# A change to a kernel

A Trainium2 kernel in raw Bass. Each change is traced through the code before it is run; then its result is given, and at the end why.

## The inputs

From the reference program:

~~~python
kernel_name = 'mk_cond_seq_d4_seqx_r4_2608f1'
~~~

The reference program's inputs, by name, type and shape:

~~~text
x: float32 [32, 64, 256]
cond_1024: float32 [32, 256]
mask_BxS_bf0: bool [32, 64]
L0_cond_w_adaln1: float32 [512, 256]
L0_cond_b_adaln1: float32 [512]
L0_cond_w_adaln2: float32 [512, 256]
L0_cond_b_adaln2: float32 [512]
L0_cond_wq: float32 [256, 256]
L0_cond_bq: float32 [256]
L0_cond_wk: float32 [256, 256]
L0_cond_bk: float32 [256]
L0_cond_wv: float32 [256, 256]
L0_cond_bv: float32 [256]
L0_cond_wo: float32 [256, 256]
L0_cond_bo: float32 [256]
L0_cond_w1: float32 [1024, 256]
L0_cond_b1: float32 [1024]
L0_cond_w2: float32 [256, 1024]
L0_cond_b2: float32 [256]
L1_cond_norm1_w: float32 [256]
L1_cond_norm1_b: float32 [256]
L1_cond_norm2_w: float32 [256]
L1_cond_norm2_b: float32 [256]
L1_cond_adaln1_W: float32 [256, 768]
L1_cond_adaln1_b: float32 [768]
L1_cond_adaln2_W: float32 [256, 768]
L1_cond_adaln2_b: float32 [768]
L1_cond_in_proj_W: float32 [256, 1024]
L1_cond_conv_w: float32 [512, 1, 4]
L1_cond_conv_b: float32 [512]
L1_cond_x_proj_W: float32 [512, 80]
L1_cond_dt_proj_W: float32 [16, 512]
L1_cond_dt_proj_b: float32 [512]
L1_cond_A_log: float32 [512, 32]
L1_cond_Dp: float32 [512]
L1_cond_out_proj_W: float32 [512, 256]
L1_cond_w1: float32 [256, 384]
L1_cond_w2: float32 [256, 384]
L1_cond_w3: float32 [384, 256]
L2_cond_Wqkv: float32 [256, 768]
L2_cond_Wproj: float32 [256, 256]
L2_cond_bproj: float32 [256]
L2_cond_W1: float32 [256, 1024]
L2_cond_b1: float32 [1024]
L2_cond_W2: float32 [1024, 256]
L2_cond_b2: float32 [256]
L2_cond_g1: float32 [256]
L2_cond_be1: float32 [256]
L2_cond_g2: float32 [256]
L2_cond_be2: float32 [256]
L2_cond_Wada: float32 [256, 1536]
L2_cond_bada: float32 [1536]
L3_cond_adaln_mamba_w: float32 [256, 768]
L3_cond_adaln_mamba_b: float32 [768]
L3_cond_adaln_mlp_w: float32 [256, 768]
L3_cond_adaln_mlp_b: float32 [768]
L3_cond_mlp_w1: float32 [256, 512]
L3_cond_mlp_w2: float32 [256, 512]
L3_cond_mlp_w3: float32 [512, 256]
L3_cond_fwd_in_w: float32 [256, 1024]
L3_cond_fwd_xproj_w: float32 [512, 640]
L3_cond_fwd_dt_bias: float32 [512]
L3_cond_fwd_A_log: float32 [512, 64]
L3_cond_fwd_D: float32 [512]
L3_cond_fwd_out_w: float32 [512, 256]
L3_cond_bwd_in_w: float32 [256, 1024]
L3_cond_bwd_xproj_w: float32 [512, 640]
L3_cond_bwd_dt_bias: float32 [512]
L3_cond_bwd_A_log: float32 [512, 64]
L3_cond_bwd_D: float32 [512]
L3_cond_bwd_out_w: float32 [512, 256]
~~~

## The kernel

This version passes the check below. Parts that the changes do not touch are left out, as marked.

~~~python
import itertools
from contextlib import ExitStack
import numpy as np
import concourse.bass as bass
from concourse import mybir
P = 128
D = 256
KC = D // P
BATCH, SEQ = 32, 64
TOKENS = BATCH * SEQ
T = 512
NBLK = TOKENS // T
BB = T // SEQ
# ... lines 14 to 18 left out
DI = 512
DC = DI // P
SCALED = 3
# ... lines 22 to 38 left out
VCONV = _at
NVEC = _at + 16
# ... lines 41 to 54 left out
SCALE, SHIFT, GATE = range(3)
# ... lines 56 to 61 left out
RUNS = 2 * NBLK
HIDDEN1 = 3
LOOKAHEAD = 3
RING = 4
DECAYS = {1: 6, 3: 7}
# ... lines 67 to 72 stand in the diff
    return 2 <= r < RUNS and r % 2 == 0
def pipe_jobs3(r):
    run, head = 0 <= r < RUNS, r < RUNS - 1
    jobs = []
    if r >= 3 and r % 2:
        jobs += [("down1", DC, 3)]
# ... lines 79 to 104 left out
def pipe_jobs1(r):
    head, tail = r < RUNS - 1, r >= 2 and r % 2 == 0
    first, gated = r % 2 == 1 and head, r >= 3 and r % 2 == 1 or r == RUNS
    norms = tail or r % 2 == 1 and r > 0
    jobs = []
# ... lines 110 to 115 left out
    if r == RUNS:
        jobs += [("var", KC, 10)]
    if gated:
        jobs += [(f"gate{j}", KC, 3) for j in range(HIDDEN1)]
    if r < RUNS and norms:
        jobs += [("var", KC, 3 if tail or gated and not first else 16)]
# ... lines 122 to 128 stand in the diff
    if gated:
        jobs += [("down0", HIDDEN1, 3), ("down1", HIDDEN1, 8)]
    elif head and r % 2:
        jobs[-1] = ("dt3", 1, 12)
    if 0 <= r and r % 2 == 0 and head:
        jobs += [(f"z{j}", KC, 3) for j in range(DC)]
# ... lines 135 to 137 left out
class Plan:
# ... lines 139 to 147 left out
    def read(self, name, later):
        return self.piece(name, self.at[name][1] - 1) + later
class Pipe:
    def __init__(self, states, together, jobs, stride, starts):
        self.states, self.together, self.jobs = states, together, jobs
# ... lines 153 to 160 left out
PIPES = {1: Pipe(32, 2, pipe_jobs1, 1, lambda r: 2 if r % 2 else 12 if r >= 2 else 28),
         3: Pipe(64, 1, pipe_jobs3, 2, lambda r: 2 if r >= 3 and r % 2 else 13 if r >= 1 else 3)}
SKIPS = (17, 19, 21, 23)
def pipe_steps1():
    pe, act, dve, pool = [], [], [], []
    for r in range(-1, RUNS + 1):
        head, tail = r < RUNS - 1, r >= 2 and r % 2 == 0
        first, gated = r % 2 == 1 and head, r >= 3 and r % 2 == 1 or r == RUNS
# ... lines 169 to 186 left out
        ups = [f"up{j}" for j in range(HIDDEN1)] if gated else []
        if gated:
            a += [f"gate{j}" for j in range(HIDDEN1)] + ([] if first else ["silu_g"])
        if not first:
            v += ups
# ... lines 192 to 201 stand in the diff
            g += ["product0", "product1"]
        if gated:
            v += ["down0", "end0", "down1", "end1"]
        if 0 <= r and r % 2 == 0 and head:
# ... lines 206 to 216 left out
        run, head = 0 <= r < RUNS, r < RUNS - 1
# ... lines 218 to 336 left out
def build(nc, a, out, c_rows):
# ... lines 338 to 341 left out
    with ctx:
# ... lines 343 to 347 left out
        MOD = sb("modulation", [P, len(SITES), 3, KC, BATCH])
        VEC = sb("vectors", [P, NVEC])
# ... lines 350 to 362 left out
        WC = sb("weights_c", [P, 15360])
        WORK = sb("work", [P, 21504])
        PS = ctx.enter_context(nc.psum_tensor("psum", [P, 8, T], f32))
        def region(base, at, *dims):
            n = int(np.prod(dims))
            v = base[:, at:at + n]
            if len(dims) == 1:
                return v
            names = "abcd"[:len(dims)]
            return v.rearrange(f"p ({' '.join(names)}) -> p {' '.join(names)}",
                               **{k: s for k, s in zip(names[1:], dims[1:])})
# ... lines 374 to 379 left out
        S = region(WORK, 14336, PAIRS, HEADS, SEQ)
# ... lines 381 to 392 left out
        Z1, XS1, XC1 = (region(WORK, o, DC, T) for o in (1024, 3072, 5120))
        SOFT1 = region(WORK, 19456, DC, T)
        YT1 = lambda r: region(WORK, 19456, TT, DI) if r < RUNS else region(WC, 6720, TT, DI)
        SG1 = lambda r: region(WORK, 19456, HIDDEN1, T) if r < RUNS else region(WC, 6720, HIDDEN1, T)
        GLU1 = lambda r: region(WORK, 9216, HIDDEN1, T) if r < RUNS else region(WC, 13824, HIDDEN1, T)
        XDBL = region(WC, 6208, T)
        A1 = region(WC, 15168, DC, 32)
# ... lines 400 to 406 stand in the diff
                    ring=[region(WORK, 11264 + 2048 * i, 2, T, 2) for i in range(RING)],
                    c=region(WA, 0, 2, 2, T), xs=XS1, soft=lambda r: SOFT1)}
        H3 = region(WA, 2048, KC, T)
        Z3, XS3 = region(WORK, 1024, DC, T), region(WORK, 3072, DC, T)
        SPENT = MOD[:, :, :, :, :].rearrange("p s k c b -> p (s k c b)")
        DA3 = [region(WORK, 14336 + o, T) for o in (0, 512, 1024, 1536)] + [region(WC, 5632, T), region(WC, 6144, T)]
# ... lines 413 to 418 left out
        BCROW = region(WC, 14848, T)
        HALF = [slice(0, T // 2), slice(T // 2, T)]
        XC_L, SQ_L, RSTD_L = region(WORK, 5120, KC, T), region(WORK, 6144, KC, T), region(WORK, 7168, T)
        SG_L, GLU_L = region(WORK, 9216, DC, T), region(WORK, 11264, DC, T)
# ... lines 423 to 429 stand in the diff
            diagonal=region(WORK, 20992, 2, 2, P),
            decay=DA3,
            b=[region(WORK, 20480 + 256 * i, TT, 64) for i in range(2)],
            ring=[region(WORK, 16384, 2, T, 2), region(WORK, 18432, 2, T, 2),
                  region(WC, 9728, 2, T, 2), region(WC, 11776, 2, T, 2)],
# ... lines 435 to 447 left out
        W1 = dict(inp=region(WC, 0, KC, 2 * DI), bc=region(WC, 2048, DC, 80), dt=region(WC, 2368, DI),
# ... lines 449 to 498 left out
        def _(sp):
# ... lines 500 to 531 left out
            sp.dma_start(squares.rearrange("t (a n) c -> t a (n c)", n=TT),
                         NIL.unsqueeze(1).broadcast_to([P, most // TT, T])).then_inc(dma_nil, 16)
# ... lines 534 to 541 left out
            def c_row(l, r, rows):
                sp.wait_ge(pipe[l]["act"].semaphore, pipe[l]["act"].lead(f"bc@{r - 1}"))
                sp.dma_start(c_rows[r % 2, 0:PIPES[l].states, :], rows).then_inc(crow_out[l], 16)
# ... lines 545 to 582 left out
            sp.wait_ge(scan_sems[1]["prod_ready"], RUNS * PIPES[1].states)
# ... lines 584 to 646 left out
        def _(pe):
            def pipeline(l):
                pl, st, ss, buf = PIPES[l], pipe[l], scan_sems[l], AHEAD[l]
                mine = st["pe"]
                pe.wait_ge(dma_w[l], 16 * NW[l])
                def made(engine, name):
                    pe.wait_ge(st[engine].semaphore, st[engine].lead(name))
# ... lines 654 to 667 left out
                    def product(name, readers, weights, moving, ready=None, rows=P):
                        bank = next(banks)
                        for k in range(len(moving)):
                            yield plan.piece(name, k)
                            if k == 0:
                                claim(bank, *readers)
                            if ready:
                                ready(k)
                            last = nc.tensor.matmul(PS[0:rows, bank, :], weights[k], moving[k],
                                                    start=(k == 0), stop=(k == len(moving) - 1))
                        last.then_inc(mine.sem(f"{name}@{r}"), 1)
# ... lines 679 to 688 left out
                def chunk(w, j):
                    return [w[:, k, j * P:(j + 1) * P] for k in range(w.shape[1])]
                def tail(r, product, turn, by, yt, w, loaded=None):
# ... lines 692 to 694 left out
                    def gated(k):
# ... lines 696 to 715 left out
                def beside1(r):
                    product, turn, by = jobs_of(r)
                    head, ends = r < RUNS - 1, r >= 2 and r % 2 == 0
                    norm1, gated = r % 2 == 1 and head, r >= 3 and r % 2 == 1 or r == RUNS
# ... lines 720 to 745 left out
                    def up():
                        for j in range(HIDDEN1):
                            yield from product(f"up{j}", [by("dve", f"up{j}")], chunk(WM1["w2"], j), h2)
                    if gated and not norm1:
# ... lines 750 to 756 stand in the diff
                            yield from up()
                    if head:
                        for j in range(DC):
                            yield from product(f"dt{j}", [by("dve", f"dt{j}")], [W1["dt"][0:32, j * P:(j + 1) * P]],
                                               [XDBL[0:32, :]], first(lambda: made("act", f"bc@{r}")))
# ... lines 762 to 881 left out
                def scan_input(q):
# ... lines 883 to 885 left out
                    if j == 0:
                        if n == 0:
                            made("dve", f"dtx3@{r - 1}")
                        pe.wait_ge(ss["scaled_ready"], s + 1)
                        if n >= 2 * MADE_HERE and n % 2 == 0:
                            pe.wait_ge(diagonal_loaded[l][n // 2 % 2],
                                       16 * (r * (pl.states // 4 - MADE_HERE // 2) + n // 4 - MADE_HERE // 2 + 1))
# ... lines 893 to 900 stand in the diff
                    for t in range(scaled):
                        last = nc.tensor.transpose(PS[:, bank, t * P:(t + 1) * P],
                                                   buf["scaled"][s % INPUTS][t][:, j * P:(j + 1) * P], IDENT[:, :])
                    last.then_inc(ss["input_ready"], 1)
                def add_up(s, i):
# ... lines 906 to 910 left out
                    if i == 0:
                        pe.wait_ge(ss["prod_ready"], s + 1)
# ... lines 913 to 918 left out
                    if i == TT - 1:
                        last.then_inc(ss["sum_done"], 1)
                def add_skip(r, i):
# ... lines 922 to 928 left out
                    if i == TT - 1:
                        last.then_inc(ss["skip_added"], 1)
# ... lines 931 to 954 left out
            def attention(l, following, preceding=None):
                st = steps[l]
                mine = st["pe"]
                def made(engine, name):
                    pe.wait_ge(st[engine].semaphore, st[engine].lead(name))
                reader = {}
                def claim(bank, *readers):
                    for semaphore, count in reader.get(bank, ()):
# ... lines 963 to 981 left out
                for i in range(-1 if l == 0 else 0, NBLK + 1):
                    now, mlp, nxt = 0 <= i < NBLK, i >= 1, i < NBLK
                    def by(engine, name):
                        return st[engine].semaphore, st[engine].lead(f"{name}@{i}")
                    def ahead(second, last):
                        name = second if l == 0 else last
                        while i == NBLK and name and pipe[l + 1]["pe"].next < pipe[l + 1]["pe"].place[f"{name}@-1"]:
                            next(following)
# ... lines 990 to 992 left out
                    def product(name, bank, reads, weights, moving, ready=None):
                        claim(bank, reads)
                        for k in range(len(moving)):
                            if ready:
                                ready(k)
                            last = nc.tensor.matmul(PS[:, bank, :], weights[k], moving[k],
                                                    start=(k == 0), stop=(k == len(moving) - 1))
                        last.then_inc(mine.sem(f"{name}@{i}"), 1)
# ... lines 1001 to 1184 left out
        def _(act):
# ... lines 1186 to 1193 left out
            def pipeline(l):
                pl, st, ss, buf = PIPES[l], pipe[l], scan_sems[l], AHEAD[l]
                mine = st["act"]
                def made(engine, name):
                    act.wait_ge(st[engine].semaphore, st[engine].lead(name))
# ... lines 1199 to 1202 left out
                def copy_sums(r, yt, done):
                    yield 6
                    made("pe", f"dtx3@{r - 2}")
                    act.wait_ge(ss["sum_done"], r * pl.states)
# ... lines 1207 to 1213 left out
                def deviation(r, plan, rstd, done):
                    yield plan.read("var", 2)
                    made("pe", f"var@{r}")
                    f(rstd, rstd, ACT.Ln, bias=EPSC[:, 0:1]).then_inc(done("var"), 1)
# ... lines 1218 to 1232 left out
                def scaled_inputs(r, plan, bank, done):
                    for t in (0, 1):
                        yield plan.read(f"dtx{t}", 2)
                        made("pe", f"dtx{t}@{r}")
                        f(buf["dtx"][(r + 1) % 2][:, t, :], bank[f"dtx{t}"], ACT.Copy).then_inc(done(f"dtx{t}"), 1)
                def beside1(r):
                    plan, bank, done = jobs_of(r)
                    head, ends = r < RUNS - 1, r >= 2 and r % 2 == 0
                    norm1, gated = r % 2 == 1 and head, r >= 3 and r % 2 == 1 or r == RUNS
                    norms = ends or r % 2 == 1 and r > 0
                    def silu_x(at, source, ready):
                        yield at
                        ready()
                        tables(SILU)
                        if gated and r < RUNS:
                            made("act", f"gate2@{r}")
# ... lines 1249 to 1256 stand in the diff
                        far, near = TAP1[:, j % 2, 0, :], TAP1[:, j % 2, 1, :]
                        f(far, bank[f"in{j}"], ACT.Copy).then_inc(done(f"raw{j}"), 1)
                        made("act", f"raw{j}@{r}")
                        at = VCONV + j * 4
                        f(near, far, ACT.Copy, scale=VEC[:, at + 1:at + 2]).then_inc(done(f"near{j}"), 1)
                        made("act", f"near{j}@{r}")
                        f(far, far, ACT.Copy, scale=VEC[:, at:at + 1]).then_inc(done(f"far{j}"), 1)
                    def low_rank():
                        yield plan.read("bc", 2)
                        made("pe", f"bc@{r}")
                        if r >= 0:
                            act.wait_ge(crow_out[1], 16 * (r + 1))
# ... lines 1269 to 1275 stand in the diff
                        yield from copy_sums(r, YT1(r), done)
                    if head and r % 2 == 0:
                        yield from silu_x(25, XC1, added)
                    if norms:
# ... lines 1280 to 1284 left out
                    if gated:
                        for j in range(HIDDEN1):
                            yield plan.read(f"gate{j}", 2)
                            made("pe", f"gate{j}@{r}")
                            f(SG1(r)[:, j, :], bank[f"gate{j}"], ACT.Copy).then_inc(done(f"gate{j}"), 1)
                        if not norm1:
                            yield from gate(r, SG1(r), plan.read("gate2", 4), "gate2", "silu_g", done)
# ... lines 1292 to 1300 stand in the diff
                    if 0 <= r and r % 2 == 0 and head:
                        yield from gate(r, Z1, plan.read("z3", 5), "z3", "silu_z", done, "dve")
                    if head:
                        yield plan.read("bt", 2)
# ... lines 1305 to 1312 left out
                def beside3(r):
# ... lines 1314 to 1331 left out
                    if closes(r):
                        made("act", f"gate3@{r}")
                        f(SG3, SG3, ACT.Silu).then_inc(done("silu_g"), 1)
                    if head:
                        made("dve", f"in3@{r}")
                        f(XS3, XS3, ACT.Silu).then_inc(done("silu_x"), 1)
# ... lines 1338 to 1341 left out
                    if head:
# ... lines 1343 to 1347 left out
                        f(BCROW, bank["bc"], ACT.Copy).then_inc(done("bc"), 1)
# ... lines 1349 to 1356 left out
                def finish():
                    def done(name):
                        return mine.sem(name)
                    def bank_pair(first):
                        return PS[:, first:first + 2, :].rearrange("p b (j n) -> p (b j) n", n=T // 2)
                    act.wait_ge(ss["sum_done"], RUNS * pl.states)
# ... lines 1363 to 1367 left out
                    for i in range(2):
                        made("pe", f"var_{i}")
                        f(RSTD_L[:, HALF[i]], PS[:, 4 + i, 0:T // 2], ACT.Ln, bias=EPSC[:, 0:1]).then_inc(done(f"var_{i}"), 1)
# ... lines 1371 to 1376 left out
                def decay_of(q):
# ... lines 1378 to 1384 left out
                    if q >= DECAYS[l]:
                        act.wait_ge(ss["state_ready"], q - DECAYS[l] + 1)
# ... lines 1387 to 1389 left out
                    f(seqs[:, :, lo:lo + SEQ - 1], dts[:, :, lo:lo + SEQ - 1], ACT.Exp,
                      scale=rate).then_inc(ss["decay_ready"], 1)
                def scale_input(s, t):
                    r, n = divmod(s, pl.states)
                    if t == 0 and s >= INPUTS:
                        act.wait_ge(ss["input_ready"], (s - INPUTS + 1) * DC)
                    if n == 0:
                        if t == 0:
                            made("act", f"dtx1@{r - 1}")
                        if t == 2:
                            made("dve", f"dtx2@{r - 1}")
# ... lines 1401 to 1407 stand in the diff
                    if t < scaled:
                        last = f(buf["scaled"][s % INPUTS][t], buf["dtx"][r % 2][:, t, :], ACT.Copy, scale=weight)
                        if t == scaled - 1 and loaded:
                            last.then_inc(ss["scaled_ready"], 1)
                    elif not loaded:
                        f(buf["diagonal"][:, s // 2 % 2, s % 2, :], IDENT[:, :], ACT.Copy,
                          scale=weight).then_inc(ss["scaled_ready"], 1)
# ... lines 1415 to 1435 left out
            def attention(l, following, preceding=None):
# ... lines 1437 to 1439 left out
                for i in range(-1 if l == 0 else 0, NBLK + 1):
                    now, mlp, nxt = 0 <= i < NBLK, i >= 1, i < NBLK
                    def made(engine, name):
                        act.wait_ge(st[engine].semaphore, st[engine].lead(f"{name}@{i}"))
                    def done(name):
                        return mine.sem(f"{name}@{i}")
                    def ahead(second, last):
                        name = second if l == 0 else last
                        while i == NBLK and name and pipe[l + 1]["act"].next < pipe[l + 1]["act"].place[f"{name}@-1"]:
                            next(following)
# ... lines 1450 to 1452 left out
                    def project(name, dst, bank):
                        for c in range(KC):
                            made("pe", f"{name}{c}")
                            f(dst[:, c, :], PS[:, bank + c, :], ACT.Identity,
                              bias=vec(cfg["b" + name], c)).then_inc(done(f"{name}{c}"), 1)
# ... lines 1458 to 1460 left out
                    def rsqrt(name, bank, rstd):
                        made("pe", f"{name}_var")
                        f(rstd, PS[:, bank, :], ACT.Ln, bias=EPSC[:, 0:1]).then_inc(done(f"{name}_var"), 1)
# ... lines 1464 to 1485 left out
                    def gelus(*chunks):
                        tables(GELU)
                        for j in chunks:
                            made("pe", f"up{j}")
                            f(G[l][:, j, :], PS[:, (6, 7, 5)[j % 3], :], ACT.Gelu,
                              bias=vec(cfg["b1"], j)).then_inc(done(f"gelu{j}"), 1)
# ... lines 1492 to 1551 left out
        def _(dve):
# ... lines 1553 to 1557 left out
            def pipeline(l):
                pl, st, ss, buf = PIPES[l], pipe[l], scan_sems[l], AHEAD[l]
                mine = st["dve"]
                def made(engine, name):
                    dve.wait_ge(st[engine].semaphore, st[engine].lead(name))
# ... lines 1563 to 1566 left out
                def by_sequence(ap):
                    return ap.rearrange("p (b s) -> p b s", s=SEQ)
                def zero_first(q):
                    col = SEQ - 1 if q // pl.steps % 2 else 0
                    v.memset(by_sequence(buf["decay"][q % DECAYS[l]])[:, :, col:col + 1], 0.0).then_inc(ss["zeroed"], 1)
                def gated(r, plan, bank, done, name, total, c, b, site):
# ... lines 1573 to 1576 left out
                    v.tensor_tensor(product, product, gate, ALU.mult).then_inc(done(name), 1)
# ... lines 1578 to 1580 left out
                def tail(r, plan, bank, done, yt, z, z_made, b, between=()):
                    yield 9
                    made("pe", f"dtx3@{r - 2}")
                    dve.wait_ge(ss["sum_done"], r * pl.states)
# ... lines 1585 to 1588 left out
                    for i in range(TT):
# ... lines 1590 to 1594 left out
                        v.tensor_tensor(paired(YG, i), bank[f"ytb{i}"].rearrange("p (t j) -> p j t", j=2),
                                        paired(z, i), ALU.mult).then_inc(done(f"ytb{i}"), 1)
# ... lines 1597 to 1604 left out
                def normed(r, plan, bank, done):
# ... lines 1606 to 1608 left out
                    v.tensor_tensor(XC, XC, bank["var"].unsqueeze(1).broadcast_to([P, KC, T]),
                                    ALU.mult).then_inc(done("normed"), 1)
# ... lines 1611 to 1616 left out
                def scaled_inputs(r, plan, bank, done):
                    for t in (2, 3):
                        yield plan.read(f"dtx{t}", 3)
                        made("pe", f"dtx{t}@{r}")
# ... lines 1621 to 1648 stand in the diff
                    norm1, mlp = r % 2 == 1 and head, r >= 3 and r % 2 == 1 or r == RUNS
                    norms = ends or r % 2 == 1 and r > 0
                    nb = (r + 1) // 2 % NBLK if r % 2 else r // 2 - 1
                    if ends:
# ... lines 1653 to 1659 left out
                    if mlp:
                        for j in range(HIDDEN1):
# ... lines 1662 to 1664 left out
                            v.tensor_tensor(GLU1(r)[:, j, :], SG1(r)[:, j, :], bank[f"up{j}"],
                                            ALU.mult).then_inc(done(f"up{j}"), 1)
# ... lines 1667 to 1680 left out
                def beside3(r):
# ... lines 1682 to 1715 left out
                    if closes(r):
                        for j in range(DC):
# ... lines 1718 to 1720 left out
                            v.tensor_tensor(GLU3[:, j, :], SG3[:, j, :], bank[f"up{j}"],
                                            ALU.mult).then_inc(done(f"up{j}"), 1)
# ... lines 1723 to 1729 left out
                def finish():
                    b = NBLK - 1
                    def done(name):
                        return mine.sem(name)
# ... lines 1734 to 1737 left out
                    def residual(name, total, i, bank, site):
# ... lines 1739 to 1742 left out
                        v.tensor_tensor(product, product, gate, ALU.mult).then_inc(done(f"{name}_{i}"), 1)
                        made("dve", f"{name}_{i}")
                        x = X[:, :, b * T + i * T // 2:b * T + (i + 1) * T // 2]
                        v.tensor_tensor(x, x, halved(PS[:, bank, :]), ALU.add).then_inc(done(f"{total}_{i}"), 1)
                    dve.wait_ge(ss["sum_done"], RUNS * pl.states)
# ... lines 1748 to 1764 left out
                    for i in range(2):
                        made("act", f"rstd_{i}")
                        made("pool", f"scaled_{i}")
                        v.tensor_tensor(XC_L[:, :, HALF[i]], XC_L[:, :, HALF[i]],
                                        RSTD_L[:, HALF[i]].unsqueeze(1).broadcast_to([P, KC, T // 2]),
                                        ALU.mult).then_inc(done(f"normed_{i}"), 1)
                    for i in range(2):
                        made("pe", f"up_{i}")
                        made("act", f"silu_g_{i}")
                        v.tensor_tensor(GLU_L[:, :, HALF[i]], SG_L[:, :, HALF[i]], bank_pair(2 + 2 * i),
                                        ALU.mult).then_inc(done(f"up_{i}"), 1)
# ... lines 1776 to 1781 left out
                for q in range(pl.scans):
                    s, j = divmod(q, DC)
                    r, step = divmod(q, pl.steps)
                    dve.wait_ge(ss["input_ready"], q + 1)
                    dve.wait_ge(ss["decay_ready"], q + 1)
                    if j == 0 and s >= RING:
                        dve.wait_ge(ss["sum_done"], s - RING + 1)
                    if step < DECAYS[l]:
                        dve.wait_ge(ss["zeroed"], r * DECAYS[l] + step + 1)
                    along = slice(None, None, -1) if r % 2 else slice(None)
                    v.tensor_tensor_scan(buf["ring"][s % RING][:, j // 2, along, j % 2], buf["decay"][q % DECAYS[l]][:, along],
                                         PS[:, 4 + q % LOOKAHEAD, along], 0.0, ALU.mult,
                                         ALU.add).then_inc(ss["state_ready"], 1)
                    soon = q + DECAYS[l] - 1
                    if q > 0 and soon < pl.scans and soon % pl.steps < DECAYS[l]:
                        dve.wait_ge(ss["state_ready"], q)
# ... lines 1798 to 1809 left out
            def attention(l, following, preceding=None):
# ... lines 1811 to 1846 left out
                for i in range(-1 if l == 0 else 0, NBLK + 1):
                    now, mlp, nxt = 0 <= i < NBLK, i >= 1, i < NBLK
                    upcoming = 2 * l if i + 1 < NBLK else 2 * l + 2
                    def made(engine, name, at=i):
                        dve.wait_ge(st[engine].semaphore, st[engine].lead(f"{name}@{at}"))
                    def done(name):
                        return mine.sem(f"{name}@{i}")
                    def ahead(second, last):
                        name = second if l == 0 else last
                        while i == NBLK and name and pipe[l + 1]["dve"].next < pipe[l + 1]["dve"].place[f"{name}@-1"]:
                            next(following)
# ... lines 1858 to 1860 left out
                    def residual(total, source, at, c, bank, bias, gate):
# ... lines 1862 to 1867 left out
                        by_sequence = MOD[:, gate, GATE, c, (i - 1) * BB:i * BB].unsqueeze(2).broadcast_to([P, BB, SEQ])
                        v.scalar_tensor_tensor(out=seqs(PS[:, bank, :]), in0=seqs(PS[:, bank, :]), scalar=bias,
                                               in1=by_sequence, op0=ALU.add,
                                               op1=ALU.mult).then_inc(done(f"{total}{c}_gated"), 1)
# ... lines 1872 to 1877 left out
                    def add_chunks(name, of, to):
                        v.tensor_tensor(to[:, 0, :], of[:, 0], of[:, 1], ALU.add).then_inc(done(name), 1)
                    def normed(name, h, rstd):
                        made("act", f"{name}_rstd")
                        made("dve", f"{name}_scaled")
                        v.tensor_tensor(h, h, rstd.unsqueeze(1).broadcast_to([P, KC, T]),
                                        ALU.mult).then_inc(done(f"{name}_normed"), 1)
# ... lines 1885 to 1888 left out
                    def seen(p):
# ... lines 1890 to 1892 left out
                        v.scalar_tensor_tensor(
                            out=s, in0=PS[:, 0:2, :].rearrange("p c (h m) -> p (c h) m", m=SEQ),
                            scalar=float(HD) ** -0.5, in1=add.unsqueeze(1).broadcast_to([P, HEADS, SEQ]),
                            op0=ALU.mult, op1=ALU.add).then_inc(done(f"seen{p}"), 1)
# ... lines 1897 to 1910 left out
                            site_made(s, (7, 6, 5)[s % 3])
                    behind("mean")
                    if mlp:
                        for c, bank in enumerate((7, 3)):
                            residual("x", "proj", i - 1, c, bank, vec(cfg["bo"], c), site(0))
                        made("dve", "x1")
                        add_chunks("ln2_added", X[:, :, (i - 1) * T:i * T], LN_A[1])
                        ahead("conv0_3", "in1")
                    if nxt:
                        if l == 0 and i + 1 < NBLK:
                            dve.wait_ge(dma_x[i + 1], 16)
                        n = (i + 1) % NBLK
# ... lines 1923 to 1929 stand in the diff
                    if mlp:
                        if l == 0 and i == NBLK:
                            site_made(6, 4)
                        made("act", "ln2_square")
                        add_chunks("ln2_squares", LN_A[1], LN_A[1])
                        v.tensor_tensor(both(H2), both(LN_A[0]), wide(2 * l + 1, SCALE, i - 1),
                                        ALU.mult).then_inc(done("ln2_scaled"), 1)
# ... lines 1937 to 1958 left out
                    if nxt:
                        v.tensor_tensor(both(NEXT_A[0]), both(NEXT_A[0]), wide(upcoming, SCALE, (i + 1) % NBLK),
                                        ALU.mult).then_inc(done("next_scaled"), 1)
# ... lines 1962 to 1999 left out
        def _(pool):
# ... lines 2001 to 2008 left out
            def pipeline(l):
                pl, st, ss, buf = PIPES[l], pipe[l], scan_sems[l], AHEAD[l]
                mine = st["pool"]
                halves = (slice(0, 2), slice(2, 4))
                def made(engine, name):
                    pool.wait_ge(st[engine].semaphore, st[engine].lead(name))
                def sequences(ap):
                    return ap.rearrange("p c (b s) -> p c b s", s=SEQ)
                def by_sequence(ap):
                    return ap.rearrange("p (b s) -> p b s", s=SEQ)
                def wide(site, kind, b):
                    return MOD[:, site, kind, :, b * BB:(b + 1) * BB].unsqueeze(3).broadcast_to([P, KC, BB, SEQ])
                def skip(r, done):
                    at = VCOL["L1_cond_Dp" if l == 1 else f"L3_cond_{DIRS[r % 2]}D"]
                    for i, two in enumerate(halves):
# ... lines 2024 to 2027 left out
                        g.tensor_tensor(to.rearrange("p (t j) -> p j t", j=2), buf["xs"][:, two, :],
                                        VEC[:, at + 2 * i:at + 2 * i + 2].unsqueeze(2).broadcast_to([P, 2, T]),
                                        ALU.mult).then_inc(done(f"skip{i}"), 1)
                def add_halves(name, of, done):
                    g.tensor_tensor(SQ[:, 0, :], of[:, 0, :], of[:, 1, :], ALU.add).then_inc(done(name), 1)
                def norm(r, plan, done, site, to, nb, free, later=None):
# ... lines 2034 to 2042 left out
                    g.tensor_tensor(sequences(XC), sequences(XC), wide(site, SCALE, nb),
                                    ALU.mult).then_inc(done("scaled"), 1)
# ... lines 2045 to 2051 left out
                def multiply(r, i, done):
                    dt, two = buf["dt"][(r + 1) % 2], halves[i]
                    made("act", f"softplus@{r}")
                    g.tensor_tensor(buf["soft"](r)[:, two, :], dt[:, two, :], buf["xs"][:, two, :],
                                    ALU.mult).then_inc(done(f"product{i}"), 1)
                def beside1(r):
# ... lines 2058 to 2060 left out
                    def done(name):
                        return mine.sem(f"{name}@{r}")
                    if 0 <= r < RUNS:
                        yield from skip(r, done)
                    if norm1:
# ... lines 2066 to 2072 stand in the diff
                                made("act", f"{scaled}{j}@{r}")
                                made("dve", f"back{j}_1@{r}")
                                if shift == 3:
                                    made("pool", f"back{j}_2@{r}")
                                to = by_sequence(XC1[:, j, :])[:, :, 0:SEQ - shift]
                                of = by_sequence(TAP1[:, j % 2, 3 - shift, :])[:, :, shift:SEQ]
                                g.tensor_tensor(to, to, of, ALU.add).then_inc(done(f"back{j}_{shift}"), 1)
# ... lines 2080 to 2086 left out
                    def done(name):
                        return mine.sem(f"{name}@{r}")
# ... lines 2089 to 2100 left out
                def finish():
                    def modulate(name, to, of, kind, op, i):
                        b = (NBLK - 1) * BB
                        mod = MOD[:, 7, kind, :, b + i * BB // 2:b + (i + 1) * BB // 2]
                        g.tensor_tensor(sequences(to[:, :, HALF[i]]), sequences(of[:, :, HALF[i]]),
                                        mod.unsqueeze(3).broadcast_to([P, KC, BB // 2, SEQ]),
                                        op).then_inc(mine.sem(f"{name}_{i}"), 1)
# ... lines 2108 to 2113 left out
                def fourth_chunk(s):
                    r, n = divmod(s, pl.states)
                    if n < INPUTS:
                        made("act", f"bt@{r - 1}")
# ... lines 2118 to 2135 stand in the diff
                    g.tensor_tensor(state, state, row.unsqueeze(1).unsqueeze(3).broadcast_to([P, 2, T, 2]),
                                    ALU.mult).then_inc(ss["prod_ready"], 1)
                    r, n = divmod(s, pl.states)
# ... lines 2139 to 2149 left out
            def attention(l, preceding=None):
# ... lines 2151 to 2157 left out
                for i in range(NBLK):
                    def made(engine, name):
                        pool.wait_ge(st[engine].semaphore, st[engine].lead(f"{name}@{i}"))
# ... lines 2161 to 2171 left out
                    def normalise(p):
                        made("dve", f"inverse{p}")
                        g.tensor_tensor(S[:, p, :, :], S[:, p, :, :],
                                        inverse[:, p, :].unsqueeze(2).broadcast_to([P, HEADS, SEQ]),
                                        ALU.mult).then_inc(mine.sem(f"norm{p}@{i}"), 1)
# ... lines 2177 to 2190 left out
                    if l == 0 and i == 0:
                        pool.wait_ge(mods_psum, SITES_AHEAD)
                        g.memset(W1["dt"][0:32, :], 0.0).then_inc(rank_zeroed, 1)
# ... lines 2194 to 2233 left out
~~~

## The check

Each version is built for the chip and then run in the instruction-level simulator with its race detector on. The run must end, and the outputs must be finite and agree with the reference within bounds. A version can fail by a data race, a semaphore race, a deadlock, NaN or inf, wrong values, a read of memory that it has not written, or a refusal by the build. The simulator fills memory that was never written with NaN and refuses most reads of bytes that still belong to an earlier tile.

## Change 1, to the kernel above

~~~diff
--- before.py
+++ after.py
@@ -67,6 +67,8 @@
 INPUTS = 3
 MADE_HERE = 2
 PREPARE = 10
+CONVOLVE = {True: [("conv", 0), ("back", 0), ("back", 1), ("conv", 1), ("conv", 2), ("back", 2), ("conv", 3), ("back", 3)],
+            False: [("conv", 0), ("back", 0), ("back", 1), ("conv", 1), ("conv", 2), ("conv", 3)]}
 def normalises(r):
     return r % 2 == 1 and 0 < r < RUNS - 1 or closes(r)
 def closes(r):
@@ -122,7 +124,7 @@
     if gated and not first:
         jobs += [(f"up{j}", KC, 3) for j in range(HIDDEN1)]
     if first:
-        jobs += [(f"in{j}", KC, 10) for j in range(DC - 1)] + [("in3", KC, 14 if gated else 12), ("bc", DC, 3)]
+        jobs += [(f"in{j}", KC, 7 if r < 0 else 10) for j in range(DC - 1)] + [("in3", KC, 15 if gated else 12), ("bc", DC, 3)]
         jobs += [(f"up{j}", KC, 3) for j in range(HIDDEN1)] if gated else []
     if head:
         jobs += [(f"dt{j}", 1, 4) for j in range(DC)]
@@ -192,10 +194,10 @@
         if r < RUNS and norms:
             a += ["var", "rstd"]
         if first:
-            v += [n for j in range(DC) for n in (f"conv{j}_0", f"back{j}_0", f"back{j}_1", f"conv{j}_1", f"conv{j}_2",
-                                                 f"conv{j}_3")] + ups
-            g += [f"back{j}_{k}" for j in range(DC) for k in (2, 3)]
-            a += [f"{n}{j}" for j in range(DC) for n in ("raw", "near", "far")] + (["silu_g"] if gated else []) + ["silu_x", "bc"]
+            v += [f"{d}{j}_{i}" for j in range(DC) for d, i in CONVOLVE[r < 0]] + ups
+            g += [f"back{j}_{i}" for j in range(DC) for i in (2, 3)] if r >= 0 else []
+            taps = [f"{n}{j}" for j in range(DC) for n in ("raw", "near", "far")] if r >= 0 else []
+            a += taps[:9] + (["silu_g"] if gated else []) + ["silu_x"] + taps[9:] + ["bc"]
         if head:
             a += ["softplus"]
             v += [f"dt{j}" for j in range(DC)]
@@ -400,7 +402,7 @@
         AHEAD = {
             1: dict(dt=(region(WORK, 7168, DC, T), region(WA, 4096, DC, T)),
                     dtx=(region(WORK, 9216, TT, DI), region(WA, 2048, TT, DI)),
-                    by_pool=None, scaled=[[region(WC, 6720 + 1536 * i + 512 * t, DI) for t in range(SCALED)] for i in range(INPUTS)],
+                    by_pool=lambda s: False, scaled=[[region(WC, 6720 + 1536 * i + 512 * t, DI) for t in range(SCALED)] for i in range(INPUTS)],
                     diagonal=region(WC, 14400, 2, 2, P),
                     decay=[region(WC, 11328 + 512 * i, T) for i in range(DECAYS[1])],
                     b=[region(WC, 14912 + 128 * i, TT, 32) for i in range(2)],
@@ -423,7 +425,7 @@
         AHEAD[3] = dict(
             dt=(region(WORK, 5120, DC, T), region(WORK, 7168, DC, T)),
             dtx=(region(WORK, 9216, TT, DI), region(WA, 2048, TT, DI)),
-            by_pool=0,
+            by_pool=lambda s: s % INPUTS == 0 or s % INPUTS == 2 and closes(s // 64) and s % 2 == 0,
             scaled=[[region(WORK, 11264 + o, DI) for o in (0, 512, 1024)] + [region(SPENT, T, DI)],
                     [region(WORK, 11264 + o, DI) for o in (1536, 2048, 2560)],
                     [region(WORK, 0, DI), region(WORK, 512, DI), region(WC, 13824, DI), region(WC, 14336, DI)]],
@@ -750,7 +752,7 @@
                         yield from up()
                     if norm1:
                         for j in range(DC):
-                            yield from product(f"in{j}", [by("act", f"raw{j}")], chunk(W1["inp"], j), h,
+                            yield from product(f"in{j}", [by("act", f"raw{j}") if r >= 0 else by("dve", f"conv{j}_3")], chunk(W1["inp"], j), h,
                                                first(lambda: h_made(r)))
                         yield from low_rank()
                         if gated:
@@ -893,8 +895,8 @@
                     if q >= LOOKAHEAD:
                         pe.wait_ge(ss["state_ready"], q - LOOKAHEAD + 1)
                     scaled = len(buf["scaled"][s % INPUTS])
-                    if j == 0 and s % INPUTS == buf["by_pool"]:
-                        pe.wait_ge(ss["fourth_ready"], s // INPUTS + 1)
+                    if j == 0 and buf["by_pool"](s):
+                        pe.wait_ge(ss["fourth_ready"], len([k for k in range(s + 1) if buf["by_pool"](k)]))
                     if scaled == SCALED:
                         nc.tensor.matmul(PS[:, bank, SCALED * P:T], buf["dtx"][r % 2][:, SCALED, j * P:(j + 1) * P],
                                          buf["diagonal"][:, s // 2 % 2, s % 2, :], start=True, stop=True)
@@ -1249,8 +1251,8 @@
                             f(SG1(r), SG1(r), ACT.Silu).then_inc(done("silu_g"), 1)
                         f(XS1, source, ACT.Silu).then_inc(done("silu_x"), 1)
                         tables(EXP_LN)
-                    def taps(j, later):
-                        yield plan.read(f"in{j}", later)
+                    def taps(j):
+                        yield plan.read(f"in{j}", 6)
                         made("dve", f"conv{j}_3@{r}")
                         if j >= 2:
                             made("pool", f"back{j - 2}_3@{r}")
@@ -1269,7 +1271,7 @@
                         f(XDBL[0:80, :], bank["bc"][0:80, :], ACT.Copy).then_inc(done("bc"), 1)
                     def added():
                         act.wait_ge(ss["skip_added"], r + 1)
-                        made("pool", f"back3_3@{r - 1}")
+                        made("pool" if r >= 2 else "dve", f"back3_3@{r - 1}")
                     def convolved():
                         made("dve", f"conv3_3@{r}")
                     if ends:
@@ -1292,9 +1294,12 @@
                     if r < RUNS and norms:
                         yield from deviation(r, plan, bank["var"], done)
                     if norm1:
-                        for j in range(DC):
-                            yield from taps(j, 9)
+                        if r >= 0:
+                            for j in range(DC - 1):
+                                yield from taps(j)
                         yield from silu_x(plan.read("in3", 7), XS1, convolved)
+                        if r >= 0:
+                            yield from taps(DC - 1)
                         yield from low_rank()
                     if head:
                         yield from softplus(r, plan, done)
@@ -1401,7 +1406,7 @@
                     weight = buf["b"][r % 2][:, t, n:n + 1]
                     scaled = len(buf["scaled"][s % INPUTS])
                     loaded = n >= 2 * MADE_HERE or scaled == TT
-                    if s % INPUTS == buf["by_pool"]:
+                    if buf["by_pool"](s):
                         scaled = SCALED
                     if n < INPUTS and t == SCALED and scaled == TT:
                         made("dve", f"dtx3@{r - 1}")
@@ -1621,28 +1626,31 @@
                         v.tensor_copy(buf["dtx"][(r + 1) % 2][:, t, :], bank[f"dtx{t}"]).then_inc(done(f"dtx{t}"), 1)
                 def convolve(r, plan, bank, done, j):
                     x = by_sequence(bank[f"in{j}"])
-                    ahead, back = by_sequence(XS1[:, j, :]), by_sequence(XC1[:, j, :])
-                    tap = lambda shift: VEC[:, VCONV + j * 4 + 3 - shift:VCONV + j * 4 + 4 - shift]
+                    totals = {"conv": by_sequence(XS1[:, j, :]), "back": by_sequence(XC1[:, j, :])}
                     bias = vec("L1_cond_conv_b", j)
                     yield plan.read(f"in{j}", 3)
                     made("pe", f"in{j}@{r}")
                     if r >= 0:
                         dve.wait_ge(ss["skip_added"], r + 1)
-                    v.tensor_scalar(XS1[:, j, :], bank[f"in{j}"], tap(0), bias, ALU.mult,
-                                    ALU.add).then_inc(done(f"conv{j}_0"), 1)
-                    v.tensor_scalar(back[:, :, SEQ - 1:SEQ], x[:, :, SEQ - 1:SEQ], tap(0), bias, ALU.mult,
-                                    ALU.add).then_inc(done(f"back{j}_0"), 1)
-                    yield plan.read(f"in{j}", 4)
-                    made("dve", f"conv{j}_0@{r}")
-                    v.scalar_tensor_tensor(out=back[:, :, 0:SEQ - 1], in0=x[:, :, 1:SEQ], scalar=tap(1),
-                                           in1=ahead[:, :, 0:SEQ - 1], op0=ALU.mult,
-                                           op1=ALU.add).then_inc(done(f"back{j}_1"), 1)
-                    for shift in (1, 2, 3):
-                        yield plan.read(f"in{j}", 4 + shift // 2)
-                        made("dve", f"back{j}_1@{r}" if shift == 1 else f"conv{j}_{shift - 1}@{r}")
-                        inside = ahead[:, :, shift:SEQ]
-                        v.scalar_tensor_tensor(out=inside, in0=x[:, :, 0:SEQ - shift], scalar=tap(shift), in1=inside,
-                                               op0=ALU.mult, op1=ALU.add).then_inc(done(f"conv{j}_{shift}"), 1)
+                    for i, (d, shift) in enumerate(CONVOLVE[r < 0]):
+                        weight = VEC[:, VCONV + j * 4 + 3 - shift:VCONV + j * 4 + 4 - shift]
+                        if i > 1:
+                            yield plan.read(f"in{j}", 3 + i // 2)
+                        if (d, shift) == ("conv", 0):
+                            v.tensor_scalar(XS1[:, j, :], bank[f"in{j}"], weight, bias, ALU.mult,
+                                            ALU.add).then_inc(done(f"conv{j}_0"), 1)
+                            continue
+                        if (d, shift) == ("back", 0):
+                            v.tensor_scalar(totals[d][:, :, SEQ - 1:SEQ], x[:, :, SEQ - 1:SEQ], weight, bias, ALU.mult,
+                                            ALU.add).then_inc(done(f"back{j}_0"), 1)
+                            continue
+                        before = {("back", 1): f"conv{j}_0", ("conv", 1): f"back{j}_1"}
+                        made("dve", before.get((d, shift), f"{d}{j}_{shift - 1}") + f"@{r}")
+                        inside = slice(0, SEQ - shift) if d == "back" else slice(shift, SEQ)
+                        of = x[:, :, shift:SEQ] if d == "back" else x[:, :, 0:SEQ - shift]
+                        plus = totals["conv" if shift == 1 else d][:, :, inside]
+                        v.scalar_tensor_tensor(out=totals[d][:, :, inside], in0=of, scalar=weight, in1=plus,
+                                               op0=ALU.mult, op1=ALU.add).then_inc(done(f"{d}{j}_{shift}"), 1)
                 def beside1(r):
                     plan, bank, done = jobs_of(r)
                     head, ends = r < RUNS - 1, r >= 2 and r % 2 == 0
@@ -1923,7 +1931,7 @@
                         add_chunks("next_added", X[:, :, n * T:(n + 1) * T], NEXT_A[1])
                     if mlp:
                         centre("ln2", LN_A[0], 5, i - 1)
-                        ahead("conv2_0", "in3")
+                        ahead("conv1_1", "in3")
                     if nxt:
                         centre("next", NEXT_A[0], 4, (i + 1) % NBLK)
                     behind("normed")
@@ -2066,7 +2074,7 @@
                         yield from norm(r, plan, done, 2 if head else 4, H, nb, f"z3@{r - 1}" if r > 0 else None)
                     if ends:
                         yield from norm(r, plan, done, 3, H1B, nb, f"up2@{r - 1}" if r >= 4 else None)
-                    if r % 2 and head:
+                    if r % 2 and head and r >= 0:
                         for j in range(DC):
                             for shift, scaled in ((2, "near"), (3, "far")):
                                 yield plan.read(f"in{j}", 5 + shift)
@@ -2118,18 +2126,19 @@
                         made("dve", f"dtx3@{r - 1}")
                     if s >= INPUTS:
                         pool.wait_ge(ss["input_ready"], (s - INPUTS + 1) * DC)
-                    g.tensor_scalar(buf["scaled"][s % INPUTS][SCALED], buf["dtx"][r % 2][:, SCALED, :],
-                                    buf["b"][r % 2][:, SCALED, n:n + 1], None, ALU.mult).then_inc(ss["fourth_ready"], 1)
+                    g.tensor_tensor(buf["scaled"][s % INPUTS][SCALED], buf["dtx"][r % 2][:, SCALED, :],
+                                    buf["b"][r % 2][:, SCALED, n:n + 1].broadcast_to([P, DI]),
+                                    ALU.mult).then_inc(ss["fourth_ready"], 1)
                 yield from beside(-1)
                 yield
-                if buf["by_pool"] is not None:
+                if buf["by_pool"](0):
                     pool.wait_ge(steps[l - 1]["dve"].semaphore, steps[l - 1]["dve"].lead(f"end1@{NBLK}"))
-                    fourth_chunk(buf["by_pool"])
+                    fourth_chunk(0)
                 for s in range(RUNS * pl.states):
                     if s % 2 == 0:
                         pool.wait_ge(c_loaded[l][s // 2 % 2], 16 * (s // 4 + 1))
                     pool.wait_ge(ss["state_ready"], s * DC + DC)
-                    if s % INPUTS == buf["by_pool"] and s + INPUTS < RUNS * pl.states:
+                    if s + INPUTS < RUNS * pl.states and buf["by_pool"](s + INPUTS):
                         fourth_chunk(s + INPUTS)
                     state = buf["ring"][s % RING]
                     row = buf["c"][:, s // 2 % 2, s % 2, :]
~~~

### Trace

1. The hunks, in order.
 - `CONVOLVE` is added: eight tap operations for r < 0, six otherwise.
 - `pipe_jobs1`: spacing of `in{j}` becomes 7 for r < 0, and `in3` becomes 15 when gated.
 - `pipe_steps1`: DVE names follow `CONVOLVE`. Pool `back` names and ACT tap names exist only for r >= 0. ACT's tap 3 moves behind `silu_x`.
 - `AHEAD[1]`/`AHEAD[3]`: `by_pool` becomes a predicate. Layer 3 adds slot 2 on some even s.
 - PE `beside1`: for r < 0 the reader of bank `in{j}` is `by("dve", f"conv{j}_3")`.
 - PE `scan_input`: the `fourth_ready` count is now a count of earlier pool chunks.
 - ACT `taps`, `added` and the order in `beside1` change.
 - ACT `scale_input` calls the predicate.
 - DVE `convolve` is rewritten as a loop; `ahead` takes `conv1_1`.
 - Pool: `back` loop only for r >= 0; `fourth_chunk` uses `tensor_tensor`; the predicate guards it.

2. The predicate. For layer 1 it is always False, as `s % INPUTS == None` was. For layer 3, s = 0, 3, 6 are true; s = 2 asks `closes(0)`, false. In run 2, s = 128 has 128 % 3 = 2, is even, and `closes(2)` holds, so pool makes it. s = 131 is odd, false; s = 134 is true. Slot 2 has four regions, the last at WC 14336 to 14848, which ends where `BCROW` begins. Index `SCALED` = 3 is within it.

3. Does the `fourth_ready` count match? Pool issues `fourth_chunk(0)`, then `fourth_chunk(s + INPUTS)` in ascending s, one increment each. PE waits for the number of true k in 0..s. For s = 128, multiples of three up to 126 number 43, plus 128 itself gives 44; pool's 44th increment is chunk 128. The count agrees.

4. Does ACT still write slot 2's fourth chunk when pool does? `loaded` is computed with `scaled` = 4, so it is True. Then `scaled = SCALED`, so t = 3 falls through both branches, and t = 2 increments `scaled_ready`. When the writer switches between ACT and pool, both wait for `input_ready` at `(s - INPUTS + 1) * DC`, and PE's read behind that count had waited for the previous writer. This closes.

5. The new pool operand: `tensor_tensor` of two SBUF inputs of shape [128, 512], the second a [P, 1] column broadcast. Both lie in SBUF, as the Trainium skill's GPSIMD page demands, since that engine has no PSUM port. It closes.

6. ACT order for r >= 0. Names: taps 0 to 2 (nine), `silu_g` if gated, `silu_x`, taps 3, `bc`. Emission: `taps(0..2)`, `silu_x` (with `silu_g` inside), `taps(3)`, `low_rank`. They agree. The bank of `in3` stays held until `raw3`, because its reader for r >= 0 is still ACT's `raw{j}`, which itself waits for `conv{j}_3`, the last DVE tap in the False list. At r = -1 the ACT list is `silu_x`, `bc`, matching the code.

7. `added` at r = 0 waits for `back3_3@-1` on DVE, where that name now lives; at r = 2 it waits on pool for run 1. Both names exist.

8. DVE data order at r = -1, chunk 0: `conv0_0`, `back0_0`, `back0_1` (waits `conv0_0`), `conv0_1` (waits `back0_1`), `conv0_2` (waits `conv0_1`), `back0_2` (waits `back0_1`), `conv0_3` (waits `conv0_2`), `back0_3` (waits `back0_2`). `back0_1` reads XS1 before `conv0_1` modifies it. The `back0_1` wait count also covers `back0_0`, which precedes it in the list. The taps are in order.

9. Who is the last reader of the PSUM bank at r = -1? Each `scalar_tensor_tensor` has `in0=of`, with `of = x[:, :, shift:SEQ]` for "back", and `x = by_sequence(bank[f"in{j}"])`. The True list ends `("conv", 3), ("back", 3)`. So `back{j}_3` reads columns 3..63 of each sequence from the bank after `conv{j}_3`.

10. Does the claim wait for it? `product(f"in{j}", [by("act", f"raw{j}") if r >= 0 else by("dve", f"conv{j}_3")], ...)` names `conv{j}_3` as the reader. The next product on that bank waits only for that count, one increment short of `back{j}_3`. The Trainium skill's PSUM page says that TensorE writing a bank × quadrant while VectorE reads it is a collision, and that nothing in the hardware arbitrates.

11. Could another wait cover it? The lines choosing the banks are left out, so each rotation is tried.
 - One bank: `in1` overwrites `in0`, with only the claim and `h_made` before it; `back0_3` is uncovered.
 - Two or three banks: `in2` or `in3` takes the bank of `in0` with the same claim; DVE conv results of later chunks are not waited for unless through another bank's claim. With two banks `in3` after `in1` needs `conv1_3`, which covers `back0_3` but not `back1_3`; `in2` itself stays bare.
 - Four banks: `bc` follows `silu_x`, which waits for `conv3_3`; that covers `back0_3` to `back2_3`. But `dt2` then takes the bank of `in3`, ordered only through `bc` and `conv3_3`, never `back3_3`.
 So the gap remains for any rotation of one to four banks. Scans hold 4 to 6 of the eight banks in the running pipeline, so a larger rotation would be needed to hide it.

12. Does program order help? PE and DVE are separate streams, and a DVE count of `conv{j}_3` says nothing about the instruction behind it. Later yields place `back{j}_3` at plan step read+6 of its job, but such placement orders issue on one engine only, not across two.

13. The remaining places: pool waits for `back{j}_*` at r = -1 vanish with their loop, and XC1 is then written by DVE alone. `conv1_1` exists in the r = -1 names for `ahead`. The lines giving ACT's and PE's `ahead` names are left out.

14. Weighing: the predicate, the counts and the tap order hold. The bank release at r = -1 is one DVE instruction early, for four chunks in a row, in the pipeline's opening. The forecast is an unordered PE write against the DVE read in `back{j}_3`, a data race on a PSUM bank that the detector should report on every schedule that reuses the bank by this claim.

Verdict before the run: it fails with a data race (chance of passing: 9 in 100).

### Result

The version failed with a data race.

~~~text
PsumBankConflict: PSUM bank conflict (core 0): PE WRITE(psum) and the earlier DVE READ(psum) both use PSUM bank 3, partitions 0-31, and nothing orders them: the earlier instruction is DVE instruction #227 and engine PE is only synchronized with DVE instructions through #226.
Prior Instruction I-47538 : DVE TensorScalarPtr wait:S[dve_pipe1]>=30 out=[dt.float32@work_set+6656:[[21504, 128], [64, 8], [1, 61]]] in=[dt.float32@psum_set+1539:[[4096, 128], [64, 8], [1, 61]], dt.float32@vectors_set+130:[[134, 128], [1, 1]], dt.float32@work_set+6656:[[21504, 128], [64, 8], [1, 61]]] op0=AluOpType.mult reverse0=False op1=AluOpType.add reverse1=False apply_transpose=False is_tensor_scalar_addr=False is_scalar_tensor_tensor=True is_tensor_tensor_scan=False negate_second_output=False  update:S[dve_pipe1]++1
Current Instruction I-3001 :  PE Matmult wait:S[act_pipe1]>=2 out=[dt.float32@psum_set+1536:[[4096, 128], [1, 512]]] in=[dt.float32@weights_c_set+6208:[[15360, 32], [1, 512]], dt.float32@weights_c_set+2624:[[15360, 32], [1, 128]]] start_tensor_calc=True stop_tensor_calc=True tile_size=(32, 128) tile_position=(0, 0)  update:S[pe_pipe1]++1
~~~

## Trying a fix

Steps 9 to 11 found this: PE `dt2@-1` (weights at 2624 = 2368 + 256) overwrites bank 3 while `back3_3@-1`, DVE #227, reads it from offset 3. PE is ordered only through #226, `conv3_3`. The released reader must be `back{j}_3`.

~~~diff
--- before.py
+++ after.py
@@ -753,5 +753,5 @@
                     if norm1:
                         for j in range(DC):
-                            yield from product(f"in{j}", [by("act", f"raw{j}") if r >= 0 else by("dve", f"conv{j}_3")], chunk(W1["inp"], j), h,
+                            yield from product(f"in{j}", [by("act", f"raw{j}") if r >= 0 else by("dve", f"back{j}_3")], chunk(W1["inp"], j), h,
                                                first(lambda: h_made(r)))
                         yield from low_rank()
~~~

`back{j}_3` is the last entry of the True list for each chunk, so its count covers every DVE read of that bank. It stands directly behind `conv{j}_3` in the True list and before `dt0` in DVE's order, and waits for nothing from `dt2`, so a deadlock is unlikely. No count or space changes. The remaining risk is a later fault that the first one hid, in the moved tap 3 or the pool chunks of layer 3; both looked ordered. Chance of passing: 86 in 100.

The patched version passed the check.

The patched line makes PE wait for the last DVE read of each `in{j}` bank at r = -1, and the check then reports no fault; the patched version was not run on a chip. The patch cures the fault and keeps the whole change. It gives up only the overlap of `dt2` with `back3_3`. "No count or space changes" holds for increments and space, but the count that each claim awaits rises by one. No other printed place needs the same mend.

## Why change 1 failed

The deciding rule is the one that step 10 takes from the Trainium skill's PSUM page: a matmul may enter a bank and quadrant only after the last read by another engine, and a count for an earlier read does not cover a later one. Before the change, `raw{j}` stood behind `conv{j}_3`, then DVE's last read of the bank, and pool's taps read `TAP1`.

On a chip only timing separates the two: `dt2` also stands behind `silu_x` and `bc`, so the overlap is possible but perhaps rare (not run).

The trace in hindsight. The forecast was right. Steps 9 to 11 decided it, and the four-bank case of step 11 is the reported one.

The result settles step 11's open rotation as far as it matters: `in3` and `dt2` share a bank, four products apart. With that rotation the early claim, which step 14 counts for four chunks, was exposed for chunk 3 alone, since `silu_x` waits for `conv3_3` and so covers chunks 0 to 2, as step 11 itself argued.

Step 11 rested on left-out lines for the bank choice; step 13 left the `ahead` names of other engines open. The other parts of the change also stand in the patched version, which passed, though none was tested alone.

To carry over. When a change moves or reorders the reads of a PSUM bank, find the last instruction that reads it in the new order and check that the bank's release, or another wait before the next write, is for that one or for one ordered after it, since a count for an earlier instruction on the same engine leaves the later read unordered.
